# A change to a kernel

A Trainium2 kernel in Tile for eight cores. Each change is traced through the code before it is run; then its result is given, and at the end why.

## The inputs

From the reference program:

~~~python
kernel_name = 'mk_seq_postln_d1_jaxref_r8_d91f28'
~~~

The reference program's inputs, by name, type and shape, before any split over the cores:

~~~text
L0_attn_x: bfloat16 [8, 512, 256]
L0_attn_w_qkv: bfloat16 [256, 768]
L0_attn_w_out: bfloat16 [256, 256]
L0_ffn_gate_w: bfloat16 [16, 256]
L0_ffn_gate_b: bfloat16 [16]
L0_ffn_w1: bfloat16 [16, 176, 256]
L0_ffn_b1: bfloat16 [16, 176]
L0_ffn_w2: bfloat16 [16, 256, 176]
L0_ffn_b2: bfloat16 [16, 256]
L0_ffn_w3: bfloat16 [16, 176, 256]
L0_ffn_b3: bfloat16 [16, 176]
L0_ffn_ws1: bfloat16 [352, 256]
L0_ffn_bs1: bfloat16 [352]
L0_ffn_ws2: bfloat16 [256, 352]
L0_ffn_bs2: bfloat16 [256]
L0_ffn_ws3: bfloat16 [352, 256]
L0_ffn_bs3: bfloat16 [352]
~~~

## The kernel

This version passes the check below.

~~~python
import concourse.bass as bass
import concourse.tile as tile
from concourse import mybir
BF = mybir.dt.bfloat16
F32 = mybir.dt.float32
FH = mybir.dt.float16
AF = mybir.ActivationFunctionType
ALU = mybir.AluOpType
AX = mybir.AxisListType
NT = 25
def input_shard_spec():
    return {"L0_attn_x": (("core_a", "core_b", "hbm"), None, None)}
def kernel(tc, ins, outs):
    nc = tc.nc
    x2 = ins["L0_attn_x"][:, :, :].rearrange("a s d -> (a s) d")
    out = outs[0]
    PE, DVE, ACT, POOL, SP = nc.tensor, nc.vector, nc.scalar, nc.gpsimd, nc.sync
    with tc.sbuf_pool(name="const", bufs=1) as cp, tc.sbuf_pool(name="work", bufs=2) as wk, \
            tc.tile_pool(name="dr", bufs=1, space=bass.MemoryType.DRAM) as dp, \
            tc.psum_pool(name="ps", bufs=1) as ps:
        xT = cp.tile([128, 2, 512], BF, name="xT")
        wq = cp.tile([128, 2, 768], BF, name="wq")
        SP.dma_start_transpose(out=xT[:], in_=x2)
        wqd = ins["L0_attn_w_qkv"][:, :].rearrange("(k p) c -> p k c", p=128)
        ACT.dma_start(out=wq[:, :, 0:512], in_=wqd[:, :, 0:512])
        ACT.dma_start(out=wq[:, :, 512:768], in_=wqd[:, :, 512:768])
        wo = cp.tile([128, 2, 256], BF, name="wo")
        ACT.dma_start(out=wo[:], in_=ins["L0_attn_w_out"][:, :].rearrange("(k p) c -> p k c", p=128))
        bn = cp.tile([128, 128], BF, name="bn")
        b2a = cp.tile([17, 256], BF, name="b2a")
        gb = cp.tile([128, 16], BF, name="gb")
        gwT = cp.tile([128, 2, 16], BF, name="gwT")
        w1T = cp.tile([128, 2, 3168], BF, name="w1T")
        w3T = cp.tile([128, 2, 3168], BF, name="w3T")
        w2T = cp.tile([128, NT, 2, 128], BF, name="w2T")
        w2n = cp.tile([128, 2, 3200], BF, name="w2n")
        wz = cp.tile([128, 512], BF, name="wz")
        DVE.memset(wz[:], 0.0)
        DVE.memset(bn[:], 0.0)
        DVE.memset(w2n[:, :, 3168:3200], 0.0)
        SP.dma_start_transpose(out=gwT[:], in_=ins["L0_ffn_gate_w"][:, :])
        SP.dma_start_transpose(out=w1T[:, :, 0:2816], in_=ins["L0_ffn_w1"][:, :, :].rearrange("e h d -> (e h) d"))
        SP.dma_start_transpose(out=w3T[:, :, 0:2816], in_=ins["L0_ffn_w3"][:, :, :].rearrange("e h d -> (e h) d"))
        SP.dma_start_transpose(out=w1T[:, :, 2816:3168], in_=ins["L0_ffn_ws1"][:, :])
        SP.dma_start_transpose(out=w3T[:, :, 2816:3168], in_=ins["L0_ffn_ws3"][:, :])
        for dt in range(2):
            SP.dma_start(out=w2n[:, dt, 0:2816].rearrange("p (e h) -> p e h", e=16),
                         in_=ins["L0_ffn_w2"][:, dt * 128:dt * 128 + 128, :].rearrange("e d h -> d e h"))
        SP.dma_start(out=w2n[:, :, 2816:3168], in_=ins["L0_ffn_ws2"][:, :].rearrange("(k p) c -> p k c", p=128))
        for dt in range(2):
            SP.dma_start_transpose(out=w2T[:, :, dt, :], in_=w2n[:, dt, :])
        pm = cp.tile([128, 2], F32, name="pm")
        pz = cp.tile([128, 4], F32, name="pz")
        POOL.memset(pz[:], 1.0)
        POOL.affine_select(pz[:], pz[:], [[-32, 4]], ALU.is_ge, 0.0, base=0, channel_multiplier=1)
        POOL.affine_select(pz[:], pz[:], [[32, 4]], ALU.is_ge, 0.0, base=15, channel_multiplier=-1)
        POOL.tensor_tensor(pz[:, 0:2], pz[:, 0:2], pz[:, 2:4], op=ALU.add)
        POOL.tensor_tensor(pm[:, 0:1], pz[:, 0:1], pz[:, 1:2], op=ALU.add)
        POOL.tensor_scalar(pm[:, 1:2], pm[:, 0:1], -1.0, 1.0, op0=ALU.mult, op1=ALU.add)
        ident = cp.tile([128, 128], BF, name="ident")
        POOL.memset(ident[:], 1.0)
        POOL.affine_select(ident[:], ident[:], [[1, 128]], ALU.is_equal, 0.0, base=0, channel_multiplier=-1)
        eb = cp.tile([128, 16], F32, name="eb")
        POOL.memset(eb[:], 2.718281828459045)
        warm = cp.tile([128, 1], F32, name="warm")
        ACT.activation(warm[:], eb[:, 0:1], AF.Exp)
        mhalf = cp.tile([128, 2], F32, name="mhalf")
        POOL.memset(mhalf[:], -0.5)
        for r0, bm, bs in ((0, "L0_ffn_b1", "L0_ffn_bs1"), (32, "L0_ffn_b3", "L0_ffn_bs3")):
            POOL.dma_start(out=bn[r0:r0 + 22, :], in_=ins[bm][:, :].flatten().rearrange("(t p) -> t p", p=128))
            POOL.dma_start(out=bn[r0 + 22:r0 + 24, :], in_=ins[bs][0:256].rearrange("(t p) -> t p", p=128))
            POOL.dma_start(out=bn[r0 + 24:r0 + 25, 0:96], in_=ins[bs][256:352].rearrange("(t p) -> t p", p=96))
        POOL.dma_start(out=gb[:], in_=ins["L0_ffn_gate_b"][:].partition_broadcast(128))
        POOL.dma_start(out=b2a[0:16, :], in_=ins["L0_ffn_b2"][:, :])
        POOL.dma_start(out=b2a[16:17, :], in_=ins["L0_ffn_bs2"][:].rearrange("(o d) -> o d", o=1))
        idh = cp.tile([128, 128], FH, name="idh")
        idf = cp.tile([128, 128], F32, name="idf")
        id2 = cp.tile([128, 2, 256], BF, name="id2")
        def identities():
            DVE.memset(id2[:], 0.0)
            DVE.tensor_copy(idh[:], ident[:])
            DVE.tensor_copy(idf[:], ident[:])
            for k in range(2):
                DVE.tensor_copy(id2[:, k, k * 128:k * 128 + 128], ident[:])
        qT = [cp.tile([128, 2, 256], FH, name=f"qT{i}") for i in range(2)]
        kT = [[cp.tile([128, 2, 256], FH, name=f"kT{i}{par}") for i in range(2)] for par in range(2)]
        vaug = cp.tile([128, 4, 16, 17], FH, name="vaug")
        DVE.memset(vaug[:, :, :, 16:17], 1.0)
        chunks = [(0, 2), (2, 1), (3, 1)]
        NC = len(chunks)
        x1T = [cp.tile([128, 2, 128 * k], BF, name=f"x1T{c}") for c, (_, k) in enumerate(chunks)]
        cwT = [cp.tile([17, 128 * k], BF, name=f"cwT{c}") for c, (_, k) in enumerate(chunks)]
        cB = [cp.tile([128, 22, 128 * k], BF, name=f"cB{c}") for c, (_, k) in enumerate(chunks)]
        mine = [cp.tile([128, k, 256], BF, name=f"mine{c}") for c, (_, k) in enumerate(chunks)]
        every = [cp.tile([128, 8, 256 * k], BF, name=f"every{c}") for c, (_, k) in enumerate(chunks)]
        bT = cp.tile([128, 64], F32, name="bT")
        bh = cp.tile([128, 32], F32, name="bh")
        def kk(hf):
            cs = slice(hf * 256, hf * 256 + 256)
            p = ps.tile([128, 2, 256], F32, name="pk", tag="m")
            for mt in range(2):
                for k in range(2):
                    PE.matmul(p[:, mt, :], lhsT=wq[:, k, 256 + mt * 128:256 + mt * 128 + 128], rhs=xT[:, k, cs],
                              start=(k == 0), stop=(k == 1))
            for par in range(2):
                DVE.tensor_scalar(kT[par][hf][:], p[:], pm[:, par:par + 1], None, op0=ALU.mult)
        def qq(hf):
            cs = slice(hf * 256, hf * 256 + 256)
            p = ps.tile([128, 2, 256], F32, name="pq", tag="h", bufs=2)
            for mt in range(2):
                for k in range(2):
                    PE.matmul(p[:, mt, :], lhsT=wq[:, k, mt * 128:mt * 128 + 128], rhs=xT[:, k, cs],
                              start=(k == 0), stop=(k == 1))
            if hf == 0:
                ACT.activation(qT[hf][:], p[:], AF.Copy)
            else:
                DVE.tensor_copy(qT[hf][:], p[:])
        def vv(hf):
            p = ps.tile([128, 2, 256], F32, name="qv", tag="h", bufs=2)
            for s in range(2):
                j = hf * 2 + s
                for k in range(2):
                    PE.matmul(p[:, s, :], lhsT=xT[:, k, j * 128:j * 128 + 128], rhs=wq[:, k, 512:768],
                              start=(k == 0), stop=(k == 1))
            DVE.tensor_copy(vaug[:, hf * 2:hf * 2 + 2, :, 0:16], p[:].rearrange("p s (h d) -> p s h d", d=16))
        def biases():
            bps = ps.tile([128, 64], BF, name="bps", tag="m")
            PE.transpose(bps[:], bn[0:64, :], ident[0:64, 0:64])
            DVE.tensor_copy(bT[:], bps[:])
            DVE.tensor_scalar(bh[:], bps[:, 0:32], 0.5, None, op0=ALU.mult)
        units = []
        for j in range(4):
            nh = (4, 2, 1, 1)[j]
            for a in range(4 // nh):
                for rp in (0, 2):
                    hs = [[8 * mt + 2 * r + par for mt in range(2) for par in range(2)][a * nh:a * nh + nh] for r in (rp, rp + 1)]
                    units.append((j, hs))
        def score(unit, sp):
            j, hs = unit
            w, nh = (j + 1) * 128, len(hs[0])
            st = sp.tile([128, 2, 512], F32, name="st", tag="st", bufs=2)
            for gi in range(nh):
                for i in range(j + 1):
                    for s in range(2):
                        h = hs[s][gi]
                        r = (h % 8) // 2
                        c = gi * w + i * 128
                        PE.matmul(st[:, s, c:c + 128], lhsT=kT[h % 2][i // 2][r * 32:r * 32 + 32, h // 8, (i % 2) * 128:(i % 2) * 128 + 128],
                                  rhs=qT[j // 2][r * 32:r * 32 + 32, h // 8, (j % 2) * 128:(j % 2) * 128 + 128], start=True, stop=True,
                                  tile_position=(r * 32, 0))
            pt = wk.tile([128, 2, 512], FH, name="pt", bufs=4)
            ACT.activation(pt[:, :, 0:nh * w], st[:, :, 0:nh * w], AF.Exp, scale=0.25)
            dv = pt[:, :, 0:nh * w].rearrange("p s (g w) -> p s g w", g=nh)[:, :, :, j * 128:j * 128 + 128]
            lsel[0] = POOL.affine_select(dv, dv, [[0, 2], [0, nh], [1, 128]], ALU.is_ge, 0.0, base=0, channel_multiplier=-1)
            return pt
        def values(unit, pt, ob):
            j, hs = unit
            o = ob[:, 0:272].rearrange("p (h d) -> p h d", d=17)
            w = (j + 1) * 128
            for s in range(2):
                for gi, h in enumerate(hs[s]):
                    for i in range(j + 1):
                        c = gi * w + i * 128
                        PE.matmul(o[:, h, :], lhsT=pt[:, s, c:c + 128], rhs=vaug[:, i, h, :], start=(i == 0), stop=(i == j))
        def post(j, ob):
            o = ob[:, 0:272].rearrange("p (h d) -> p h d", d=17)
            rs = wk.tile([128, 16], F32, name="rs")
            DVE.reciprocal(rs[:], o[:, :, 16])
            att = wk.tile([128, 256], FH, name="att")
            DVE.tensor_tensor(att[:].rearrange("p (h d) -> p h d", d=16), o[:, :, 0:16],
                              rs[:].unsqueeze(2).to_broadcast([128, 16, 16]), op=ALU.mult)
            c = max(i for i in range(NC) if chunks[i][0] <= j)
            tt = j - chunks[c][0]
            pt_ = ("m", "h", "m", "m")[j]
            tsl = slice(j * 128, j * 128 + 128)
            csl = slice(tt * 128, tt * 128 + 128)
            ap_ = ps.tile([128, 2, 128], FH, name="ap_", tag=pt_, bufs=1 + (pt_ == "h"))
            for k in range(2):
                PE.transpose(ap_[:, k, :], att[:, k * 128:k * 128 + 128], idh[:])
            attT = wk.tile([128, 2, 128], FH, name="attT")
            DVE.tensor_copy(attT[:], ap_[:])
            r1 = ps.tile([128, 256], F32, name="r1", tag=pt_, bufs=1 + (pt_ == "h"))
            for k in range(2):
                PE.matmul(r1[:], lhsT=xT[:, k, tsl], rhs=id2[:, k, :], start=(k == 0), stop=False)
            for k in range(2):
                PE.matmul(r1[:], lhsT=attT[:, k, :], rhs=wo[:, k, :], start=False, stop=(k == 1))
            st6 = wk.tile([128, 6], F32, name="st6")
            mv = wk.tile([128, 2], F32, name="mv")
            DVE.bn_stats(st6[:], r1[:])
            DVE.bn_aggr(mv[:], st6[:])
            DVE.tensor_scalar(mv[:, 1:2], mv[:, 1:2], 1e-5, None, op0=ALU.add)
            POOL.tensor_tensor(mv[:, 1:2], mv[:, 1:2], mhalf[:, 0:1], op=ALU.pow)
            x1 = wk.tile([128, 256], F32, name="x1")
            DVE.tensor_scalar(x1[:], r1[:], mv[:, 0:1], mv[:, 1:2], op0=ALU.subtract, op1=ALU.mult)
            xp = ps.tile([128, 2, 128], F32, name="xp", tag=pt_, bufs=1 + (pt_ == "h"))
            for k in range(2):
                PE.transpose(xp[:, k, :], x1[:, k * 128:k * 128 + 128], idf[:])
            DVE.tensor_copy(x1T[c][:, :, csl], xp[:])
            xlo = wk.tile([128, 2, 128], BF, name="xlo")
            DVE.tensor_tensor(xlo[:], xp[:], x1T[c][:, :, csl], op=ALU.subtract)
            gs = ps.tile([128, 16], F32, name="gs", tag=pt_, bufs=1 + (pt_ == "h"))
            for k in range(2):
                PE.matmul(gs[:], lhsT=x1T[c][:, k, csl], rhs=gwT[:, k, :], start=(k == 0), stop=False)
            for k in range(2):
                PE.matmul(gs[:], lhsT=xlo[:, k, :], rhs=gwT[:, k, :], start=False, stop=(k == 1))
            gm = wk.tile([128, 1], F32, name="gm")
            DVE.tensor_reduce(gm[:], gs[:], axis=AX.X, op=ALU.max, negate=True)
            pr = wk.tile([128, 16], F32, name="pr")
            sm = wk.tile([128, 1], F32, name="sm")
            if j < 3:
                lexp[0] = ACT.activation(pr[:], gs[:], AF.Exp, bias=gm[:], accum_out=sm[:])
            else:
                DVE.tensor_scalar(pr[:], gs[:], gm[:], None, op0=ALU.add)
                POOL.tensor_tensor(pr[:], eb[:], pr[:], op=ALU.pow)
                DVE.tensor_reduce(sm[:], pr[:], axis=AX.X, op=ALU.add)
            DVE.reciprocal(sm[:], sm[:])
            DVE.tensor_scalar(pr[:], pr[:], sm[:], None, op0=ALU.mult)
            bi = wk.tile([128, 16], F32, name="bi")
            DVE.tensor_tensor(bi[:], pr[:], gb[:], op=ALU.add)
            t8 = wk.tile([128, 8], F32, name="t8")
            DVE.max(out=t8[:], in_=bi[:])
            cw = wk.tile([128, 17], F32, name="cw")
            POOL.memset(cw[:, 16:17], 1.0)
            DVE.scalar_tensor_tensor(cw[:, 0:16], bi[:], t8[:, 5:6], pr[:], op0=ALU.is_ge, op1=ALU.mult)
            cps = ps.tile([17, 128], F32, name="cps", tag=pt_, bufs=1 + (pt_ == "h"))
            PE.transpose(cps[:], cw[:], idf[:])
            DVE.tensor_copy(cwT[c][:, tt * 128:tt * 128 + 128], cps[:])
            if tt == chunks[c][1] - 1:
                spread(c)
        def spread(c):
            W = 128 * chunks[c][1]
            cd = dp.tile([176, W], BF, name=f"cd{c}")
            SP.dma_start(out=cd[:].rearrange("(e m) s -> e m s", m=11),
                         in_=cwT[c][0:16, :].unsqueeze(1).to_broadcast([16, 11, W]))
            for q in range(8):
                SP.dma_start(out=cB[c][q * 16:q * 16 + 16, :, :],
                             in_=cd[:].rearrange("(t q) s -> q t s", q=8)[q].partition_broadcast(16))
        order = [22, 23, 24] + list(range(22))
        ybank = {}
        def up(c, n, h, tanh):
            t = order[n]
            M = 96 if t == 24 else 128
            W = 128 * chunks[c][1]
            for s, wT in ((0, w1T), (1, w3T)):
                for k in range(2):
                    PE.matmul(h[0:M, s, 0:W], lhsT=wT[:, k, t * 128:t * 128 + M], rhs=x1T[c][:, k, :],
                              start=(k == 0), stop=(k == 1))
            g = wk.tile([128, 256], BF, name="g", bufs=14)
            a = wk.tile([128, 256], BF, name="a", bufs=4)
            u = g if t >= 22 else wk.tile([128, 256], BF, name="u", bufs=14)
            if tanh:
                v = wk.tile([128, 256], BF, name="v", bufs=2)
                ACT.activation(a[0:M, 0:W], h[0:M, 0, 0:W], AF.Tanh, bias=bh[0:M, t:t + 1], scale=0.5)
                DVE.tensor_scalar(a[0:M, 0:W], a[0:M, 0:W], 0.5, 0.5, op0=ALU.mult, op1=ALU.add)
                DVE.scalar_tensor_tensor(v[0:M, 0:W], h[0:M, 0, 0:W], bT[0:M, t:t + 1], a[0:M, 0:W], op0=ALU.add, op1=ALU.mult)
                a = v
            else:
                i_act = ACT.activation(a[0:M, 0:W], h[0:M, 0, 0:W], AF.Silu, bias=bT[0:M, t:t + 1])
                if lexp[0] is not None:
                    tc.add_manual_dep(i_act.ins, lexp[0].ins.name, mybir.DependencyInfo(
                        mybir.DependencyClass.NoSync, mybir.DependencyReason.DATA), reason="act table")
                    lexp[0] = None
            DVE.scalar_tensor_tensor(u[0:M, 0:W], h[0:M, 1, 0:W], bT[0:M, 32 + t:33 + t], a[0:M, 0:W], op0=ALU.add, op1=ALU.mult)
            if t < 22:
                (POOL if c > 0 and n % 2 else DVE).tensor_tensor(g[:, 0:W], u[:, 0:W], cB[c][:, t, :], op=ALU.mult)
            return (c, n, t, M, g)
        def down(c, n, t, M, g):
            K = chunks[c][1]
            if n == 0:
                ybank[c] = (ypool[0] if c % 2 == 0 else ps).tile([128, 512], F32, name="y", tag="yo"[c % 2])
            y = ybank[c][:].rearrange("p (t d) -> p t d", t=2)
            if n == 0:
                for tt in range(K):
                    ts = slice(tt * 128, tt * 128 + 128)
                    PE.matmul(y[:, tt, :], lhsT=cwT[c][:, ts], rhs=b2a[:], start=(tt == 0), stop=False, skip_group_check=True)
                    for k in range(2):
                        PE.matmul(y[:, tt, :], lhsT=x1T[c][:, k, ts], rhs=id2[:, k, :], start=False, stop=False,
                                  skip_group_check=True)
            for tt in range(K):
                PE.matmul(y[:, tt, :], lhsT=g[0:M, tt * 128:tt * 128 + 128],
                          rhs=w2T[0:M, t, :, :].rearrange("p a b -> p (a b)"), start=False, stop=(n == NT - 1),
                          skip_group_check=True)
            if n < NT - 1:
                return
            mv = wk.tile([128, 2, 2], F32, name="mvb")
            for tt in range(K):
                st6 = wk.tile([128, 6], F32, name="st6b")
                DVE.bn_stats(st6[:], y[:, tt, :])
                DVE.bn_aggr(mv[:, tt, :], st6[:])
            DVE.tensor_scalar(mv[:, 0:K, 1], mv[:, 0:K, 1], 1e-5, None, op0=ALU.add)
            POOL.tensor_tensor(mv[:, 0:K, 1], mv[:, 0:K, 1], mhalf[:, 0:K], op=ALU.pow)
            for tt in range(K):
                DVE.tensor_scalar(mine[c][:, tt, :], y[:, tt, :], mv[:, tt, 0:1], mv[:, tt, 1:2], op0=ALU.subtract, op1=ALU.mult)
        grp = [list(range(8))]
        def send(c):
            with tc.collective(replica_groups=grp, shared_outs=[every[c][:]], sems=1) as cc:
                (recv,) = cc.sems
                inc = cc.remote_dma_broadcast_einops(every[c][:], mine[c][:].rearrange("p t d -> p (t d)"), remote_sem=recv,
                                                     repeat="R p f -> S p R f")
                cc.wait_inc(recv, inc, acquire=[every[c][:]])
            t0, K = chunks[c]
            for tt in range(K):
                for e, r in ((SP, 0), (ACT if c == NC - 1 else SP, 4)):
                    e.dma_start(out=out[r:r + 4, (t0 + tt) * 128:(t0 + tt) * 128 + 128, :].rearrange("r p d -> p r d"),
                                in_=every[c][:, r:r + 4, tt * 256:tt * 256 + 256])
        lsel, lexp, ypool = [None], [None], [None]
        pend, o, gq = [], None, []
        todo = [(c, n) for c in range(NC) for n in range(NT)]
        UP0, TANH = 14, 8
        def flush():
            nonlocal o
            unit, pt = pend.pop(0)
            if o is None:
                o = ps.tile([128, 512], F32, name="o", tag="o")
            values(unit, pt, o)
            if not pend or pend[0][0][0] != unit[0]:
                post(unit[0], o)
                o = None
        sp_order = tc.manual_schedule(engines={mybir.EngineType.SP})
        sp_order.__enter__()
        with tc.psum_pool(name="sp", bufs=1) as sp:
            with tc.manual_schedule(engines={mybir.EngineType.PE, mybir.EngineType.DVE}):
                wp = ps.tile([128, 512], F32, name="wp", tag="o")
                for _ in range(7):
                    PE.matmul(wp[:], lhsT=wz[:, 0:128], rhs=wz[:], start=True, stop=True)
                kk(0)
                qq(0)
                vv(0)
                for n in range(2):
                    pend.append((units[n], score(units[n], sp)))
                kk(1)
                qq(1)
                pend.append((units[2], score(units[2], sp)))
                flush()
                vv(1)
            identities()
            for n, unit in enumerate(units):
                if n < 3:
                    continue
                pend.append((unit, score(unit, sp)))
                if n == 6:
                    biases()
                if len(pend) > 2:
                    flush()
                if n >= UP0 and n - UP0 < TANH:
                    c, m = todo.pop(0)
                    gq.append(up(c, m, ps.tile([128, 2, 256], F32, name="h", tag="h", bufs=2), True))
        while pend:
            flush()
        tc.hold_ready_signals(grp, lsel[0].ins)
        with tc.psum_pool(name="hp", bufs=1) as hp:
            i = 0
            ypool[0] = hp
            while todo:
                c, m = todo.pop(0)
                if i % 5 < 3:
                    h = hp.tile([128, 2, 256], F32, name="h2", tag="h2", bufs=3)
                else:
                    h = ps.tile([128, 2, 256], F32, name="h", tag="h", bufs=2)
                gq.append(up(c, m, h, c == 0 and m < TANH))
                i += 1
                for _ in range(2):
                    if len(gq) > 3:
                        q = gq.pop(0)
                        down(*q)
                        if q[1] == NT - 1:
                            send(q[0])
            for q in gq:
                down(*q)
            send(NC - 1)
        sp_order.__exit__(None, None, None)
~~~

## The check

Each version is built for the chip and then run in the instruction-level simulator with its race detector on. The run must end, and the outputs must be finite and agree with the reference within bounds. A version can fail by a data race, a semaphore race, a deadlock, NaN or inf, wrong values, a read of memory that it has not written, or a refusal by the build. The simulator fills memory that was never written with NaN and refuses most reads of bytes that still belong to an earlier tile. Tile gives a tile its slot at its first write; tiles of one tag take their slots in the order in which the code first writes them, while other ready work may be reordered; a deadlock over slots is found when the kernel is built.

## Change 1, to the kernel above

~~~diff
--- before.py
+++ after.py
@@ -33,22 +33,26 @@
         w1T = cp.tile([128, 2, 3168], BF, name="w1T")
         w3T = cp.tile([128, 2, 3168], BF, name="w3T")
         w2T = cp.tile([128, NT, 2, 128], BF, name="w2T")
-        w2n = cp.tile([128, 2, 3200], BF, name="w2n")
+        w2n = [cp.tile([128, 3200], BF, name=f"w2n{i}") for i in range(2)]
         wz = cp.tile([128, 512], BF, name="wz")
         DVE.memset(wz[:], 0.0)
+        wh = cp.tile([128, 240], FH, name="wh")
+        DVE.memset(wh[:], 0.0)
         DVE.memset(bn[:], 0.0)
-        DVE.memset(w2n[:, :, 3168:3200], 0.0)
+        for dt in range(2):
+            DVE.memset(w2n[dt][:, 3168:3200], 0.0)
         SP.dma_start_transpose(out=gwT[:], in_=ins["L0_ffn_gate_w"][:, :])
         SP.dma_start_transpose(out=w1T[:, :, 0:2816], in_=ins["L0_ffn_w1"][:, :, :].rearrange("e h d -> (e h) d"))
         SP.dma_start_transpose(out=w3T[:, :, 0:2816], in_=ins["L0_ffn_w3"][:, :, :].rearrange("e h d -> (e h) d"))
         SP.dma_start_transpose(out=w1T[:, :, 2816:3168], in_=ins["L0_ffn_ws1"][:, :])
         SP.dma_start_transpose(out=w3T[:, :, 2816:3168], in_=ins["L0_ffn_ws3"][:, :])
         for dt in range(2):
-            SP.dma_start(out=w2n[:, dt, 0:2816].rearrange("p (e h) -> p e h", e=16),
-                         in_=ins["L0_ffn_w2"][:, dt * 128:dt * 128 + 128, :].rearrange("e d h -> d e h"))
-        SP.dma_start(out=w2n[:, :, 2816:3168], in_=ins["L0_ffn_ws2"][:, :].rearrange("(k p) c -> p k c", p=128))
+            ds = slice(dt * 128, dt * 128 + 128)
+            SP.dma_start(out=w2n[dt][:, 2816:3168], in_=ins["L0_ffn_ws2"][ds, :])
+            SP.dma_start(out=w2n[dt][:, 0:2816].rearrange("p (e h) -> p e h", e=16),
+                         in_=ins["L0_ffn_w2"][:, ds, :].rearrange("e d h -> d e h"))
         for dt in range(2):
-            SP.dma_start_transpose(out=w2T[:, :, dt, :], in_=w2n[:, dt, :])
+            SP.dma_start_transpose(out=w2T[:, :, dt, :], in_=w2n[dt][:])
         pm = cp.tile([128, 2], F32, name="pm")
         pz = cp.tile([128, 4], F32, name="pz")
         POOL.memset(pz[:], 1.0)
@@ -60,10 +64,8 @@
         ident = cp.tile([128, 128], BF, name="ident")
         POOL.memset(ident[:], 1.0)
         POOL.affine_select(ident[:], ident[:], [[1, 128]], ALU.is_equal, 0.0, base=0, channel_multiplier=-1)
-        eb = cp.tile([128, 16], F32, name="eb")
-        POOL.memset(eb[:], 2.718281828459045)
         warm = cp.tile([128, 1], F32, name="warm")
-        ACT.activation(warm[:], eb[:, 0:1], AF.Exp)
+        ACT.activation(warm[:], wz[:, 0:1], AF.Exp)
         mhalf = cp.tile([128, 2], F32, name="mhalf")
         POOL.memset(mhalf[:], -0.5)
         for r0, bm, bs in ((0, "L0_ffn_b1", "L0_ffn_bs1"), (32, "L0_ffn_b3", "L0_ffn_bs3")):
@@ -153,8 +155,10 @@
             dv = pt[:, :, 0:nh * w].rearrange("p s (g w) -> p s g w", g=nh)[:, :, :, j * 128:j * 128 + 128]
             lsel[0] = POOL.affine_select(dv, dv, [[0, 2], [0, nh], [1, 128]], ALU.is_ge, 0.0, base=0, channel_multiplier=-1)
             return pt
-        def values(unit, pt, ob):
+        def values(unit, pt, ob, warm):
             j, hs = unit
+            for _ in range(warm):
+                PE.matmul(ob[:, 272:512], lhsT=pt[:, 0, 0:128], rhs=wh[:, 0:240], start=False, stop=True, skip_group_check=True)
             o = ob[:, 0:272].rearrange("p (h d) -> p h d", d=17)
             w = (j + 1) * 128
             for s in range(2):
@@ -207,12 +211,9 @@
             DVE.tensor_reduce(gm[:], gs[:], axis=AX.X, op=ALU.max, negate=True)
             pr = wk.tile([128, 16], F32, name="pr")
             sm = wk.tile([128, 1], F32, name="sm")
+            ex = ACT.activation(pr[:], gs[:], AF.Exp, bias=gm[:], accum_out=sm[:])
             if j < 3:
-                lexp[0] = ACT.activation(pr[:], gs[:], AF.Exp, bias=gm[:], accum_out=sm[:])
-            else:
-                DVE.tensor_scalar(pr[:], gs[:], gm[:], None, op0=ALU.add)
-                POOL.tensor_tensor(pr[:], eb[:], pr[:], op=ALU.pow)
-                DVE.tensor_reduce(sm[:], pr[:], axis=AX.X, op=ALU.add)
+                lexp[0] = ex
             DVE.reciprocal(sm[:], sm[:])
             DVE.tensor_scalar(pr[:], pr[:], sm[:], None, op0=ALU.mult)
             bi = wk.tile([128, 16], F32, name="bi")
@@ -306,13 +307,13 @@
         lsel, lexp, ypool = [None], [None], [None]
         pend, o, gq = [], None, []
         todo = [(c, n) for c in range(NC) for n in range(NT)]
-        UP0, TANH = 14, 8
-        def flush():
+        UP0, TANH, WARM = 14, 8, 2
+        def flush(warm=0):
             nonlocal o
             unit, pt = pend.pop(0)
             if o is None:
                 o = ps.tile([128, 512], F32, name="o", tag="o")
-            values(unit, pt, o)
+            values(unit, pt, o, warm)
             if not pend or pend[0][0][0] != unit[0]:
                 post(unit[0], o)
                 o = None
@@ -331,7 +332,7 @@
                 kk(1)
                 qq(1)
                 pend.append((units[2], score(units[2], sp)))
-                flush()
+                flush(WARM)
                 vv(1)
             identities()
             for n, unit in enumerate(units):
@@ -341,7 +342,7 @@
                 if n == 6:
                     biases()
                 if len(pend) > 2:
-                    flush()
+                    flush(WARM if n < UP0 else 0)
                 if n >= UP0 and n - UP0 < TANH:
                     c, m = todo.pop(0)
                     gq.append(up(c, m, ps.tile([128, 2, 256], F32, name="h", tag="h", bufs=2), True))
~~~

### Trace

1. The diff, hunk by hunk.
 - `w2n` becomes a list of two [128, 3200] BF tiles. Their pad memsets, loads and transposes are re-addressed, and the `ws2` load is split in two.
 - New `wh` [128, 240] FH, set to zero on VectorE.
 - `eb` is removed, and the `warm` activation reads `wz[:, 0:1]`.
 - `values` gains `warm` extra matmuls into `ob[:, 272:512]`, tag "o", PSUM.
 - `post` runs the ScalarE Exp for j = 3 too, and `lexp[0]` is still set only for j < 3.
 - `WARM = 2`, `flush(warm=0)`, the call `flush(WARM)` in the manual block, and `flush(WARM if n < UP0 else 0)` in the unit loop.

2. `w2n` contents. For dt = 0, columns 0:2816 come from `ins["L0_ffn_w2"][:, ds, :]`, seen as d, e, h with 16 × 176 = 2816. Columns 2816:3168 come from `ins["L0_ffn_ws2"][ds, :]`, 352 wide, and 3168:3200 from the memset. These sum to 3200. The old `"(k p) c -> p k c"` put row k*128+p at [p, k], and `ds` selects the same rows. Every byte is written before `in_=w2n[dt][:]` is read, under the same name.

3. Transpose shape. The input is [128, 3200] and the output `w2T[:, :, dt, :]` is [128, 25, 128]; 25 × 128 = 3200. The old operand `w2n[:, dt, :]` had the same extents. The dtype is 2-byte, the destination is SBUF and the queue is SP, as the Trainium skill requires for a DMA transpose. All transposes here are on SP, so no second transposing stream appears. Tile orders each transpose after the three writers of its own tile. Closed.

4. Space. `wh` adds 480 bytes per partition and `eb` frees 64; `w2n` keeps 12800. Growth is small and needs no total. PSUM gains no tile: ps holds "m" 1, "h" 2 and "o" 1 bank, and sp holds `st` at 2 × 2 banks, making 8.

5. Is any use of `eb` left? Its readers were the `warm` activation and the j = 3 `pow`, both replaced. `wz` is memset before `ACT.activation(warm[:], wz[:, 0:1], AF.Exp)`, and Tile supplies the VectorE to ScalarE wait. A BF input and F32 output are legal for ScalarE. exp(0) = 1 is finite, and nothing reads it. The `warm` parameter of `values` and `flush` shadows the tile name with an integer, and `range(warm)` gets 2 or 0.

6. The j = 3 Exp. `gm` is the negated maximum, so the exponent is at most 0 and `pr` at most 1. The old branch computed e^(gs+gm), the same number, and `accum_out=sm[:]` replaces the reduce. `pr` and `sm` are first written here and read afterwards by `DVE.reciprocal` and `tensor_scalar`. One PSUM input and SBUF outputs are legal on ScalarE.

7. Could the manual edge to `lexp[0]` now form a cycle? For j = 0, 1, 2 `lexp[0] = ex`; the first Silu `up` takes the j = 2 instruction and clears it. That up is emitted after `while pend: flush()`, hence after j = 2. The edge points backward in program order. The j = 3 Exp has no such edge, so a Silu may precede it; that costs a table load but no correctness. No cycle.

8. Operands of the new matmul: `lhsT=pt[:, 0, 0:128]` is FH [128, 128], and `rhs=wh[:, 0:240]` is FH [128, 240]. The output is F32 [128, 240], bytes 1088 to 2048 of one 2 KiB bank. It fits exactly. For every unit nh*w is at least 128: j = 0 gives 4 × 128, j = 1 gives 2 × 256, j = 2 gives 384, j = 3 gives 512. So `pt[:, 0, 0:128]` has been written by the Exp, and for some j its diagonal part by the select. Tile orders the read after both. The same columns are read by the value matmuls anyway.

9. Do the extra matmuls disturb the head sums? Columns 0:272 hold 16 × 17 values; the extras write 272:512 only. With `start=False` they clear no bits, so even if the scheduler moves one between two value matmuls of a head, that head's running sum stays. In the other direction, a value matmul with `start=(i == 0)` clears the whole bank's bits, as the Trainium skill's PSUM page says. An extra after that overwrites its columns with 0 rather than adding. Either result is unused: `post` reads `o[:, :, 16]` and `o[:, :, 0:16]`, both inside 0:272.

10. First trip, the delicate one. The "o" slot is first held by `wp`, written seven times with `start=True` over all 512 columns and 128 partitions, value 0. The bits of 272:512 are therefore set. Then `flush(WARM)` creates `o`, and because PE is in manual order, the extra matmul is its first write. With the bits set it adds `pt`·0 to the 0 that `wp` left: 0 + 0. Does this count as a read of an earlier tile's bytes? The hardware adds in PSUM; no instruction names those bytes as an input, and nothing reads 272:512 later. Whether the simulator's stale-byte refusal covers the accumulate of a matmul is not shown by the code, so some risk remains. The bytes are not unwritten: `wp` filled them, and `wz` is zero.

11. Later trips. The second flush of j = 0 finds the bits of 272:512 cleared by the last `start=True` of the first, so extra 1 overwrites and extra 2 adds zero. When j moves to 1, `post(0, o)` has been emitted and `o = None`, so a new tile waits for the release of the old one, including VectorE's reads. Its first write is now an extra matmul, and the release wait sits there. Thus no PE write meets a VectorE read in the bank. The last extras are at n = 13; from n = 14 the count is 0.

12. Deadlock over "o". The order of first writes is `wp`, then the `o` tiles for j = 0 to 3, then `y` for c = 1. It is the same sequence as before; for its inputs each extra depends only on `pt` and `wh`, and the value matmuls after it also read `pt`. `pt` has 4 buffers with at most 3 pending. No new wait points forward. `skip_group_check=True` is passed on the extra matmuls, a flag also used by `down`.

13. Weighing. The reloads, the Exp replacement and the zero matmuls keep all values. The riskiest new access is the first extra matmul with `start=False` over the bits `wp` left set. Its data is zero and finite, and `o = ob[:, 0:272]` keeps every reader away from it. The remaining doubt is a refusal of that accumulate as a stale read. The forecast is that the version passes.

Verdict before the run: it passes the check (chance of passing: 66 in 100).

### Result

The version read memory that it had not written, or went out of bounds.

~~~text
concourse.bass_interp.WorkerFailure: Worker process crashed during simulation: 1 (exit code 1), 2 (exit code 1), 3 (exit code 1), 4 (exit code 1), 5 (exit code 1), 6 (exit code 1), 7 (exit code 1), 8 (exit code 1)
Worker 1 raised RuntimeError: Attempt to read data for psum tensor o_274 (id: 10) accessed memory that's potentially conflicting with
- wp_198 (line 324, id: 1)
(The other workers' errors are in this exception's `raised`, and on stderr.)
~~~

## Trying a fix

Step 10 located it: o_274 is the first `o`, and wp_198 (line 324) is the `wp` tile that held its slot. The first extra matmul in `values` has `start=False` over bits `wp` set, so it adds to wp's bytes. A fresh `o` needs `start=True` on its first extra only.

~~~diff
--- before.py
+++ after.py
@@ -158,6 +158,7 @@
         def values(unit, pt, ob, warm):
             j, hs = unit
-            for _ in range(warm):
-                PE.matmul(ob[:, 272:512], lhsT=pt[:, 0, 0:128], rhs=wh[:, 0:240], start=False, stop=True, skip_group_check=True)
+            for k in range(warm):
+                PE.matmul(ob[:, 272:512], lhsT=pt[:, 0, 0:128], rhs=wh[:, 0:240], start=(k == 0 and hs[0][0] == 0), stop=True,
+                          skip_group_check=True)
             o = ob[:, 0:272].rearrange("p (h d) -> p h d", d=17)
             w = (j + 1) * 128
~~~

Head 0 leads `hs[0]` only in the first unit of each `j`, so the start falls before any value matmul of that `o`, overwrites 272:512 and clears the bits wp left. Later extras keep `start=False`, so none can clear a head's partial sum if reordered. Space and slot order are unchanged. A second fault hidden behind the early stop, in the split `w2n` loads or the j = 3 Exp, is the remaining risk, judged small. Chance of passing: 86 in 100.

The patched version passed the check.

The run confirms that the first extra matmul's missing `start` was what stopped the version; the patched version was not run on a chip. The patch cures the fault and gives up no part of the change. The start at j = 1 and 2 was not tested alone. It relies on head 0 being in the first unit of each j, and at j = 1 and 2 it is emitted outside the manual PE order. The try says that every fresh `o` needs it, but in the code's order only the first does: at j = 1 and 2 the value matmuls of the tile before have already cleared the bits of 272:512, so an extra with `start=False` would overwrite there. No other place needs mending.

## Why change 1 failed

The rule that decides is the check's: the simulator "refuses most reads of bytes that still belong to an earlier tile". A matmul without `start` adds where the written-bit is set (the Trainium skill, "PSUM — Partial Sum Buffer"). The adding needs the old value, so the simulator counts it as a read.

Before the change, the first access to each `o` tile was a value matmul with `start=(i == 0)` true, which overwrote its columns and cleared the bank's bits.

On a chip the add would leave `wp`'s zero plus `pt`·0 in columns 272:512, which `post` never reads, since it takes `ob[:, 0:272]`. Only the checker objects here.

The trace in hindsight. Step 10 reached the right place but left it as a risk instead of a fault. It assumed that "no instruction names those bytes as an input". The matmul with `start=False` is that instruction: where the bits are set, an add reads its destination. The check's sentence on an earlier tile's bytes, with the simulator following the written-bits, was enough to turn the step's doubt into a finding, and that the values were zero has no bearing on it.

Step 13 carried the error on: "every reader away from it" counts only `post` as a reader, and the accumulate is kept as a mere doubt under a forecast of a pass.

Step 9 is right that `start=False` spares the head sums, but that does not make it safe as a tile's first write. The patched version keeps it on every extra except the first of an `o` tile.

Step 12 likened the flag to `down`. There the bank's first matmul has `start=(tt == 0)`, true at `tt` 0, which clears the bits before any add; the first warm matmul of an `o` tile had no such matmul of its own tile in front of it.

To carry over. When a change puts a `start=False` matmul first on a PSUM tile whose slot held another tile, treat it as a read: where the earlier tile left the written-bits set, it adds onto that tile's bytes, whether or not the result is used.
